# A change to a kernel

A Trainium2 kernel in Tile. Each change is traced through the code before it is run; then its result is given, and at the end why.

## The inputs

From the reference program:

~~~python
kernel_name = 'mk_adj_preln_d2_adj_256_86b661'
~~~

The reference program's inputs, by name, type and shape:

~~~text
x: float32 [3327, 256]
adj: float32 [3327, 3327]
L0_gnn_weight: float32 [256, 256]
L0_gnn_weight_u: float32 [4, 64, 1]
L0_gnn_weight_v: float32 [4, 64, 1]
L0_gnn_bias: float32 [1, 256]
L0_gnn_proj_w: float32 [256, 256]
L0_gnn_proj_b: float32 [256]
L1_gnn_W1: float32 [64, 256]
L1_gnn_W2: float32 [64, 64]
L1_gnn_W3: float32 [64, 256]
L1_gnn_U1: float32 [2, 256, 256]
L1_gnn_U2: float32 [2, 256, 256]
L1_gnn_ln_g: float32 [256]
L1_gnn_ln_b: float32 [256]
~~~

## The kernel

This version passes the check below. Parts that the changes do not touch are left out, as marked.

~~~python
from contextlib import ExitStack
import numpy as np
import concourse.bass as bass
import concourse.tile as tile
from concourse import mybir
from concourse.masks import make_identity
from concourse._compat import with_exitstack
FP = mybir.dt.float32
FR = mybir.dt.float32r
F8 = mybir.dt.float8e4
BF = mybir.dt.bfloat16
U32 = mybir.dt.uint32
AF = mybir.ActivationFunctionType
ALU = mybir.AluOpType
AX = mybir.AxisListType
PSUM = bass.MemoryType.PSUM
DRAM = bass.MemoryType.DRAM
P = 128
D = 256
DC = D // P
H = 4
O = D // H
QP = 32
DA = 64
STEPS = 2
SLOPE = 0.2
# ... lines 27 to 38 left out
WINDOW = 16
# ... lines 40 to 65 left out
):
    nc = tc.nc
    N = x.shape[0]
    NT = (N + P - 1) // P
    NF = N // P
    NG = (NT + 3) // 4
    BLOCKS = ((0, 6), (6, 14), (14, 22), (22, NT))
    SPREADS = ((0, 4), (4, 6), (6, 10), (10, 14), (14, 18), (18, 22), (22, NT))
    WIDE = max(t1 - t0 for t0, t1 in BLOCKS)
# ... lines 75 to 78 left out
    def rows(i):
        return min(P, N - i * P)
    const = ctx.enter_context(tc.tile_pool(name="const", bufs=1))
    small = ctx.enter_context(tc.tile_pool(name="small", bufs=3))
    dram = ctx.enter_context(tc.tile_pool(name="dram", bufs=1, space=DRAM))
# ... lines 84 to 92 left out
    adj_r = dram.tile([N, N], FP, name="adj_r")
# ... lines 94 to 120 left out
    def move_rows(queue, dst, src, pn):
        for p0, p1 in ((0, pn // 16 * 16), (pn // 16 * 16, pn)):
            if p0 < p1:
                queue.dma_start(out=dst[p0:p1], in_=src[p0:p1])
    def row_of(pool, src, name, queue=nc.sync, tag=None, bufs=None):
        t = pool.tile([P, D], FP, tag=tag or name, name=name, **({"bufs": bufs} if bufs else {}))
        queue.dma_start(out=t, in_=src.partition_broadcast(P))
        return t
# ... lines 129 to 140 left out
    def hi_and_lo(qk, p, i, s):
        pn, at = rows(i), centres[:, s : s + 1]
# ... lines 143 to 151 left out
        pn = rows(i)
# ... lines 153 to 167 left out
    def new_keys(pool):
        k_sb = pool.tile([2 * DA, N + 1], FR, tag="k_sb", name="k_sb")
        return k_sb, small.tile([2 * DA, 2], FP, tag="mean", name="mean")
# ... lines 171 to 181 left out
    def load_graph(pool, s):
        xf = new_graph(pool)
        for g0, g1 in SPREADS:
            if s == 0:
                ones_of_graph(xf, g0, g1)
            for t0, t1 in ((g0, min(g1, NF)), (max(g0, NF), g1)):
                if t0 < t1:
                    b, c = block_of(t0)
                    n0, n1 = t0 * P, min(t1 * P, N)
                    p = min(P, n1 - n0)
                    for v in range(2):
                        move_rows(
                            nc.gpsimd,
                            xf[b][:, c : c + t1 - t0, v * DX : v * DX + D].bitcast(FP),
# ... lines 196 to 204 stand in the diff
            nc.sync.dma_start(
                out=keys[0][v * DA : (v + 1) * DA, n0:n1].bitcast(FP), in_=qk_d[s][v, DA:, n0:n1]
            )
    def take_keys(keys, qk, i):
        for v in range(2):
            nc.sync.dma_start(
                out=keys[0][v * DA : (v + 1) * DA, i * P : i * P + rows(i)].bitcast(FP),
                in_=qk[DA:, v, : rows(i)].bitcast(FP),
            )
    def mean_of_keys(keys, s, part):
# ... lines 215 to 229 stand in the diff
    rdeg = const.tile([P, NT], FP, name="rdeg")
    consts = const.tile([P, 6], FP, name="consts")
    root, unroot, euler, minus1 = (consts[:, j : j + 1] for j in range(4))
    far = consts[:, 4:]
    for j, v in enumerate((ROOT, -ROOT, float(np.e), -1.0, FAR, -FAR)):
        nc.gpsimd.memset(consts[:, j : j + 1], v)
    sure = const.tile([P, STEPS * NT, 3], FP, name="sure")
    nc.gpsimd.memset(sure, 1.0)
    kept = ctx.enter_context(ExitStack())
    right = kept.enter_context(tc.tile_pool(name="right", bufs=1, side="right"))
    pq = right
# ... lines 241 to 253 stand in the diff
            if g0 < min(g1, NF):
                nc.sync.dma_start(
                    out=res[:, g0 : min(g1, NF), :],
                    in_=x[g0 * P : min(g1, NF) * P, :].rearrange("(t p) d -> p t d", p=P),
                )
            if NF < g1:
                move_rows(nc.sync, res[:, NF, :], x[NF * P :, :], rows(NF))
# ... lines 261 to 268 left out
        badd = row_of(p0, bias, "badd", nc.gpsimd)
        pb = row_of(pa, proj_b, "pb", nc.gpsimd, tag="xu")
        for g0 in range(8, NT, 4):
            load_x(g0, min(g0 + 4, NT))
        w1_sb = p0.tile([P, DC, DA], FP, name="w1_sb")
        nc.scalar.dma_start(out=w1_sb, in_=w1t.rearrange("(c p) a -> p c a", p=P))
# ... lines 275 to 281 stand in the diff
        rs = p0.tile([P, NT], FP, name="rs")
        nmr = p0.tile([P, NT], FP, name="nmr")
        wuv = p0.tile([P, DC, 2, H], FP, name="wuv")
        def stats(g0):
# ... lines 286 to 291 left out
            g.tensor_scalar(rs[:, n], mv[:, n, 1], EPS, None, ALU.add)
            g.tensor_tensor(rs[:, n], rs[:, n], mhalf.to_broadcast([P, g1 - g0]), ALU.pow)
            g.tensor_tensor(nmr[:, n], mv[:, n, 0], rs[:, n], ALU.mult)
# ... lines 295 to 301 stand in the diff
        def turn(i, k):
            hn = normed.pop(i)
            pt = bank(k, [P, 512])
            for c in range(DC):
# ... lines 306 to 312 stand in the diff
            hT, pt = turned.pop(i)
            f1, f2, pw = pt[:, D : D + H], pt[:H, D + H : D + H + P], bank(k, [P, 2, D])
            for c in range(DC):
                nc.tensor.matmul(f1, hT[:, c], wuv[:, c, 0], start=(c == 0), stop=(c == DC - 1))
            for c in range(DC):
                nc.tensor.matmul(f2, wuv[:, c, 1], hT[:, c], start=(c == 0), stop=(c == DC - 1))
# ... lines 319 to 331 stand in the diff
            nc.sync.dma_start(
                out=f2_d[:, n0:n1], in_=ef.rearrange("h t n -> h (t n)")[:, : n1 - n0]
            )
            b, c = block_of(t0)
            for h in range(H):
                nc.sync.dma_start(
                    out=xf0[b][:, c : c + t1 - t0, h * P : (h + 1) * P].bitcast(FP),
                    in_=f2_d[h, n0:n1].partition_broadcast(P).rearrange("q (t n) -> q t n", n=P),
                )
        def take(i):
            pw = made.pop(i)
            nc.vector.tensor_tensor(
                sup[:, i].rearrange("p (h o) -> p h o", h=H),
                pw[:, 0].rearrange("p (h o) -> p h o", h=H),
                eas[:, i].unsqueeze(2).to_broadcast([P, H, O]), ALU.mult,
            )
# ... lines 348 to 353 stand in the diff
            def divide(r, k):
                r.pt = bank(k, [P, HP + 1, P])
                for v in range(HP + 1):
                    nc.tensor.transpose(
                        r.pt[: r.pn, v, :], r.ot[:, v, r.t0 : r.t0 + r.pn], ident
                    )
            def normalize(r):
                pn, i, pt = r.pn, r.i, r.pt
# ... lines 362 to 368 stand in the diff
                    nc.vector.scalar_tensor_tensor(
                        x1[:pn, hs], pt[:pn, h // 2, q0 : q0 + O], rden[:pn, h : h + 1],
                        res[:pn, i, hs], ALU.mult, ALU.add,
                    )
                move_rows(nc.sync, x1_d[r.n0 : r.n0 + pn], x1, pn)
                r.x1 = x1
                st = small.tile([P, 6], FP, tag="ln_st", name="ln_st")
                nc.vector.bn_stats(st[:pn], x1[:pn])
                m = small.tile([P, 4], FP, tag="ln_m", name="ln_m")
                nc.vector.bn_aggr(m[:pn, :2], st[:pn])
                g = nc.gpsimd
                g.tensor_scalar(m[:pn, 2:3], m[:pn, 1:2], EPS, None, ALU.add)
                g.tensor_tensor(m[:pn, 2:3], m[:pn, 2:3], mhalf[:pn], ALU.pow)
                g.tensor_scalar(m[:pn, 3:], m[:pn, :1], -1.0, m[:pn, 2:3], ALU.mult, ALU.mult)
                r.m = m
            def relu(r):
                pn, i, m = r.pn, r.i, r.m
                nc.scalar.activation(
                    res[:pn, i], r.x1[:pn], AF.Relu, bias=m[:pn, 3:], scale=m[:pn, 2:3]
                )
            def store(r):
                move_rows(nc.sync, h_d[r.n0 : r.n0 + r.pn], res[:, r.i], r.pn)
            def output(r):
                r.normalize()
                r.relu()
                r.store()
            def turn(r, k):
                pn, hn = r.pn, res[:, r.i]
                pt = bank(k, [P, DC, P])
                for c in range(DC):
# ... lines 399 to 405 stand in the diff
                pq = bank(k, [P, P])
                for c in range(DC):
                    nc.tensor.matmul(
                        pq[:, :pn], wqk[:, c, :], r.hT[:, c, :pn],
                        start=(c == 0), stop=(c == DC - 1),
                    )
                r.qk = pa.tile([P, 2, P], FR, tag="qk", name="qk", bufs=4)
                r.split = hi_and_lo(r.qk, pq, r.i, 0)
                if r.i:
                    next(r.split)
            def take_keys(r):
                for _ in r.split:
                    pass
                pn, n0 = r.pn, r.n0
                take_keys(keys, r.qk, r.i)
            def store_keys(r):
                pn, n0 = r.pn, r.n0
                nc.sync.dma_start(
                    out=qk_d[0][:, :, n0 : n0 + pn].rearrange("v a n -> a v n"),
                    in_=r.qk[:, :, :pn].bitcast(FP),
                )
            def graph(r, k):
                pn, i = r.pn, r.i
                r.pu = pu = bank(k, [P, 2, D])
                for c in range(DC):
                    nc.tensor.matmul(
                        pu[:pn], r.hT[:, c, :pn], ug[:, c], start=(c == 0), stop=(c == DC - 1)
                    )
                b, c = block_of(i)
                nc.scalar.copy(xf0[b][:pn, c, :D], pu[:pn, 0])
                xu = pa.tile([P, D], FP, tag="xu", name="xu")
                nc.scalar.copy(xu[:pn], pu[:pn, 1])
                move_rows(nc.sync, p_d[r.n0 : r.n0 + pn], xu, pn)
            def take_graph(r):
                pn, n0, i = r.pn, r.n0, r.i
                b, c = block_of(i)
                xc = xf0[b][:, c]
                nc.vector.tensor_tensor(
                    xc[:pn, DX:], r.pu[:pn, 0], xc[:pn, :D].bitcast(FP), ALU.subtract
                )
                ones_of_graph(xf0, i, i + 1)
                for v in range(2):
                    move_rows(
# ... lines 449 to 455 stand in the diff
        for i in (0, 1):
# ... lines 457 to 463 stand in the diff
                )
        nc.vector.tensor_add(badd, badd, pb)
        turn(0, 6)
        for i in range(AHEAD):
            if i % 2 == 0:
                stats(i + 4)
            normalize(i + 2)
# ... lines 471 to 477 stand in the diff
        nc.scalar.copy(w1n, pt[:DA])
        pt = bank(2, [P, DC, DA])
        for c in range(DC):
            nc.tensor.matmul(pt[:, c, :], w1n[:, c, :], w2_sb, start=True, stop=True)
        nc.scalar.copy(wqk[:, :, :DA], pt)
# ... lines 483 to 489 stand in the diff
                nc.vector.scalar_tensor_tensor(o, cb, cf[:pj, j, h : h + 1], a, ALU.max, ALU.mult)
        def sum_features(accs, j, p):
            pj = rows(j)
            for m, acc in enumerate(accs[p]):
                mn = min(512, cn - 512 * m)
# ... lines 495 to 500 left out
        def sum_weights(accs, j):
            pj = rows(j)
            for m, acc in enumerate(accs[HP]):
                mn = min(512, cn - 512 * m)
                for h in range(H):
                    nc.tensor.matmul(
                        acc[h * QP : (h + 1) * QP, :mn],
                        eas[:pj, j, h : h + 1].to_broadcast([pj, QP]),
                        ws[h][:pj, 512 * m : 512 * m + mn], start=(j == 0), stop=(j == NT - 1),
                    )
        ats = {}
# ... lines 512 to 518 stand in the diff
        NB = len(BLOCKS)
        order = [(b, j) for b in range(NB) for j in range(NT)]
        for b, j in order[:3]:
            load_adj(b, j)
        on_pe, on_dve = {}, {}
        for step, (b, j) in enumerate(order):
            c0 = BLOCKS[b][0] * P
            cn = min(BLOCKS[b][1] * P, N) - c0
            if j == 0:
                ws = {}
                half = range((cn + 511) // 512)
                accs = [[bank(len(half) * p + m, [P, 512]) for m in half] for p in range(HP + 1)]
            at = ats.pop((b, j))
# ... lines 532 to 556 left out
            if j < NT - 1:
                continue
            if b == 0:
                ug = p0.tile([P, DC, 2, D], FP, tag="by", name="ug")
                for n in range(STEPS):
                    nc.sync.dma_start(
# ... lines 563 to 569 stand in the diff
                    nc.scalar.copy(ot[:, p, 512 * m : 512 * m + mn], acc[:, :mn])
            outs = [Out(c0 // P + t, ot, t * P) for t in range((cn + P - 1) // P)]
            if b < NB - 1:
                last = b == NB - 2
                for k, r in enumerate(outs):
# ... lines 575 to 584 left out
                    for when, f in (
                        (a + 1, r.output),
                        (a + (5 if last else 4), lambda r=r: (r.take_keys(), r.store_keys())),
                        (g + 1, r.take_graph),
                    ):
                        on_dve.setdefault(when, []).append(f)
        assert not on_pe
# ... lines 592 to 621 stand in the diff
                n0, n1 = t0 * P, min(t1 * P, N)
                p = min(P, n1 - n0)
# ... lines 624 to 650 stand in the diff
                todo.insert(0, (ident_r[:pn, :pn], i))
            for n, (w, c) in enumerate(todo):
                begin, end = g == 0 and n == 0, g == NG - 1 and n == len(todo) - 1
                b, at = block_of(c)
                xc = xf[b][: rows(c), at]
# ... lines 656 to 659 left out
        def add():
# ... lines 661 to 667 left out
        def high():
            nc.scalar.copy(hl[:pn, 0], ad[:pn])
        def low():
# ... lines 671 to 673 left out
        if s < STEPS - 1:
            hl = pw.tile([P, 2, D], FR, tag="hl", name="hl", bufs=1)
# ... lines 676 to 678 left out
    class Rows:
        def __init__(r, i, s):
            r.i, r.s, r.pn, r.n0 = i, s, rows(i), i * P
        def queries(r):
# ... lines 683 to 689 left out
        def logits(r, k_sb, *pieces):
            pn = r.pn
            for p in pieces:
                m0 = p * 512
                mn = min(512, N + 1 - m0)
                r.pg[p] = ps.tile([P, 512], FP, tag="lg", name="pg", bufs=3)
                for v in range(2):
                    nc.tensor.matmul(
                        r.pg[p][:pn, :mn], r.q[:, v, :pn], k_sb[:, m0 : m0 + mn],
                        start=(v == 0), stop=(v == 1),
                    )
# ... lines 701 to 707 stand in the diff
        def exp(r):
            pn = r.pn
            sc = small.tile([P, 13], FP, tag="sc", name="sc", bufs=4)
            nmu, r.cx, r.cu, r.c2, r.ssum, r.tgt, *r.guesses, r.step, r.per_g = (
                sc[:, j : j + 1] for j in range(13)
            )
# ... lines 714 to 720 stand in the diff
        def guess(r):
            pn, g = r.pn, nc.gpsimd
            l2, rs, sw, a0, m = (t[:pn] for t in r.guesses)
            ssum, tgt, step, per_g = r.ssum[:pn], r.tgt[:pn], r.step[:pn], r.per_g[:pn]
            r.ends = small.tile([P, 2, 2], FP, tag="ends", name="ends", bufs=4)
            r.at = small.tile([P, 5], FP, tag="at", name="at", bufs=4)
            at = r.at[:pn, 4:]
            g.tensor_scalar(a0, ssum, 1.0 / N, None, ALU.mult)
            g.tensor_tensor(l2, a0, root[:pn], ALU.pow)
            g.tensor_tensor(rs, a0, unroot[:pn], ALU.pow)
            g.tensor_tensor(l2, l2, rs, ALU.subtract)
            g.tensor_scalar(l2, l2, 1.0 / ROOT, 1e-3, ALU.mult, ALU.max)
            g.tensor_tensor(rs, l2, mhalf[:pn], ALU.pow)
            g.tensor_tensor(a0, l2, rs, ALU.mult)
            g.tensor_scalar(a0, a0, PHI_P, l2, ALU.mult, ALU.add)
            g.tensor_tensor(at, r.cx[:pn], a0, ALU.subtract)
            g.tensor_scalar(tgt, ssum, TOP_P, None, ALU.mult)
            g.tensor_scalar(sw, rs, ssum, FAR * DENS, ALU.mult, ALU.mult)
            g.tensor_tensor(a0, r.c2[:pn], at, ALU.subtract)
            g.tensor_tensor(a0, euler[:pn], a0, ALU.pow)
            g.tensor_tensor(m, sw, minus1[:pn], ALU.pow)
            g.tensor_scalar(m, m, FAR, None, ALU.mult)
            g.tensor_scalar(per_g, a0, m, -1.0, ALU.mult, ALU.mult)
            g.tensor_scalar(a0, a0, -BELOW[0] / half, tgt, ALU.mult, ALU.add)
            g.tensor_scalar(step, a0, m, at, ALU.mult, ALU.add)
            g.tensor_tensor(r.ends[:pn, 0, :1], tgt, sw, ALU.add)
            g.tensor_tensor(r.ends[:pn, 1, :1], tgt, sw, ALU.subtract)
            for j in (0, 2):
                g.tensor_scalar(r.at[:pn, j : j + 1], ssum, TOP_P * (1 - MARGIN), None, ALU.mult)
        def aim(r, j):
# ... lines 751 to 754 left out
            for by in (BELOW[j],) if j < PROBES - 1 else (BELOW[j], NEAR):
                aim = small.tile([P, 1], FP, tag="aim", name="aim")
                nc.scalar.activation(
                    aim[:pn], r.ea[:pn], AF.Identity, bias=r.tgt[:pn], scale=-by / half
                )
                r.aims.append(aim)
# ... lines 761 to 767 stand in the diff
            )
        def go_on(r):
            pn = r.pn
            nc.scalar.activation(r.g[:pn], r.g[:pn], AF.Copy, scale=half)
            nc.scalar.activation(
                r.at[:pn, 4:], r.g[:pn], AF.Identity, bias=r.step[:pn], scale=r.per_g[:pn]
            )
        def narrow(r, j):
# ... lines 776 to 803 left out
        def threshold(r):
# ... lines 805 to 808 left out
        def low(r):
# ... lines 810 to 814 left out
        def largest(r):
# ... lines 816 to 819 left out
        def last_kept(r):
# ... lines 821 to 833 left out
            ends = small.tile([P, 2, WINDOW], FP, tag="vends", name="vends", bufs=1)
# ... lines 835 to 842 left out
        def make_sure(r):
# ... lines 844 to 850 left out
        def keep(r):
            pn, e = r.pn, r.e[: r.pn]
            kept = small.tile([P, 1], FP, tag="kept", name="kept")
# ... lines 854 to 858 left out
        def transpose(r, *groups):
            for g in groups:
                if g == 0:
                    r.pt, r.wt = {}, {}
                r.pt[g] = ps.tile([P, 4, P], FP, tag="tr", name="pt")
                for j, c in enumerate(range(4 * g, min(4 * g + 4, NT))):
                    nc.tensor.transpose(
                        r.pt[g][: rows(c), j, : r.pn], r.e[: r.pn, c * P : c * P + rows(c)],
                        ident[: r.pn, : r.pn],
                    )
# ... lines 869 to 875 stand in the diff
                    mc = rows(NF)
                    copy(wt[:mc, nf, : r.pn], pt[:mc, nf, : r.pn])
        def product(r, xa, *groups):
            for g in groups:
                if g == 0:
                    r.acc = ps.tile([P, D], FP, tag="acca", name="acca", bufs=1)
                wt = r.wt.pop(g)
# ... lines 883 to 887 left out
        def load_sum(r):
# ... lines 889 to 891 left out
            r.x1 = pw.tile([P, D], FP, tag="y_or_x1", name="x1", bufs=1)
            move_rows(nc.sync, r.x1, x1_d[r.n0 : r.n0 + pn], pn)
        def scale(r):
# ... lines 895 to 903 left out
        def features_t(r):
            r.ft = ps.tile([P, DC, P], FP, tag="lg", name="pt", bufs=3)
# ... lines 906 to 909 left out
        def copy_features_t(r):
            r.xaT = pw.tile([P, DC, P], FP, tag="xaT", name="xaT", bufs=1)
            nc.scalar.copy(r.xaT[:, :, : r.pn], r.ft[:, :, : r.pn])
        def query(r, keys):
            r.qk = queries_and_keys(r.xaT, r.i, r.s + 1, "lg", keys)
            next(r.qk)
        def small_products(r, u_sb):
            r.pz = ps.tile([P, 2, D], FP, tag="lg", name="pz", bufs=3)
# ... lines 918 to 922 left out
        def store_features(r):
# ... lines 924 to 926 left out
        def store_sum(r, xa):
# ... lines 928 to 940 left out
    def general_cut(i, s, k_sb, pows):
        r = Rows(i, s)
        pn = r.pn
# ... lines 944 to 980 left out
        above, lim, ties, kept = col("above"), col("lim"), col("ties"), col("kept")
# ... lines 982 to 998 left out
        nc.vector.reciprocal(r.rk[:pn], kept[:pn])
        return r
    NP = (N + 1 + 511) // 512
    assert NP == 7 and NG == 7
    WT = 3
    ADJ = 3
# ... lines 1005 to 1024 stand in the diff
            a.probe d.low_part b.threshold m.logits.4 c.transpose.4 ends.dve m3.queries
            m.evict.v.3 c.copy_transposed.s.3 a.go_on d.small_products b.low ends.act
            c.transpose.5 m.evict.s.4 c.product.1 m.logits.5 a.aim.1 a.probe d.store_features
            ends.dve c.product.2 m.evict.v.5 m.logits.6 c.copy_transposed.s.4
            c.copy_transposed.s.5 c.product.3 c.product.4 d.store_sum a.narrow.1 c.transpose.6
            b.largest graph m2.logits.0 graph c.product.5 graph m.evict.s.6 a.aim.2 a.probe
# ... lines 1031 to 1048 left out
        (
# ... lines 1050 to 1078 left out
            a.narrow.1 m.evict.v.5 c.copy_transposed.s.3 c.load_sum m2.logits.1 m.exp
            m2.evict.s.0 m.evict.v.2 a.narrow.3 c.product.1 c.transpose.4 c.copy_transposed.s.4
            c.transpose.5 c.product.2 c.transpose.6 m2.logits.2 a.go_on graph m.logits.3 graph
            c.product.3 c.copy_transposed.s.5 c.product.4 m2.logits.0 b.make_sure a.probe graph
            m2.evict.s.1 a.aim.2 c.product.5 b.keep c.copy_transposed.s.6 a.aim.3 c.product.6
            a.probe ends.dve c.scale a.probe c.norm c.store_output m.logits.5
# ... lines 1085 to 1092 stand in the diff
    def parts(s, n):
        if n in PARTS[s]:
            return PARTS[s][n]
# ... lines 1096 to 1105 stand in the diff
                tiles[s, i] = Rows(i, s)
                tiles[s, i].queries()
# ... lines 1108 to 1114 stand in the diff
        def filler(share):
            nonlocal due, filled
            due += share
            while due >= 1.0 - 1e-6:
                due -= 1.0
                filled = next(graphs, "all") == "all"
# ... lines 1121 to 1123 left out
        copies = {"v": nc.vector.tensor_copy, "s": nc.scalar.copy}
        def do(r, what, args):
# ... lines 1126 to 1134 left out
            elif what == "small_products":
                f(u_sb)
            elif what == "query":
                f(next_keys if r.i >= EARLY else None)
            elif what in ("high", "low_part"):
# ... lines 1140 to 1153 stand in the diff
                        xa = right.tile([P, NT, D], FP, tag="xa", name="xa")
                if n == NT and not end:
                    while not filled:
                        filler(1.0)
                    while graph_ends:
                        end_graph(graph_ends[0][0])
# ... lines 1160 to 1184 left out
            if not end:
                keys = next_keys
                new_tile(s + 1, 1)
        filler(1.0)
        assert filled and not graph_ends
        in_traced_order(first_traced)
# ... lines 1191 to 1196 stand in the diff
        nc.vector.tensor_scalar(sure, sure, 0.0, None, ALU.is_gt)
        found = small.tile([P, 1], FP, tag="found", name="found")
        nc.vector.tensor_reduce(found, sure.rearrange("p t v -> p (t v)"), AX.X, ALU.min)
# ... lines 1200 to 1205 left out
        with tc.If(lost_v > 0):
            for s in range(STEPS):
                with ExitStack() as st:
                    pc = st.enter_context(tc.tile_pool(name=f"gc{s}", bufs=1))
                    pw = st.enter_context(tc.tile_pool(name=f"gw{s}", bufs=1))
                    pq = pw
# ... lines 1212 to 1219 stand in the diff
                    xa = pc.tile([P, NT, D], FP, name="xa")
                    for g in range(NG):
                        load_nodes(xa, s, g)
# ... lines 1223 to 1229 stand in the diff
                        for g in range(NG):
                            r.transpose(g)
                            r.copy_transposed(nc.scalar.copy, g)
                            r.product(xa, g)
                        if s == STEPS - 1:
# ... lines 1235 to 1249 left out
def kernel(**inputs):
# ... lines 1251 to 1276 left out
    for name, v in laid.items():
        v = _np.ascontiguousarray(v)
        arrays[f"in_{name}_dram"] = v
        args.append(nc.dram_tensor(f"in_{name}_dram", v.shape, _mybir.dt.from_np(v.dtype), kind="ExternalInput").ap())
    for i, (shape, dtype) in enumerate(_OUTS):
        dt = _mybir.dt.from_np(_np.dtype(dtype))
        args.append(nc.dram_tensor(f"out_{i}_dram", shape, dt, kind="ExternalOutput").ap())
# ... lines 1284 to 1288 left out
~~~

## The check

Each version is built for the chip and then run in the instruction-level simulator with its race detector on. The run must end, and the outputs must be finite and agree with the reference within bounds. A version can fail by a data race, a semaphore race, a deadlock, NaN or inf, wrong values, a read of memory that it has not written, or a refusal by the build. The simulator fills memory that was never written with NaN and refuses most reads of bytes that still belong to an earlier tile. Tile gives a tile its slot at its first write; tiles of one tag take their slots in the order in which the code first writes them, while other ready work may be reordered; a deadlock over slots is found when the kernel is built.

## Change 1, to the kernel above

~~~diff
--- before.py
+++ after.py
@@ -196,9 +196,9 @@
                             xf_d[s][n0:n1, v].rearrange("(t p) d -> p t d", p=p), p,
                         )
         return xf
+    KEY_PARTS = ((0, BLOCKS[-1][0] - 2, NT - 1, NT), (0, NT - 2, NT))
     def part_of_keys(s, part):
-        n = (EARLY if s else BLOCKS[-1][0] - 2) * P
-        return ((0, n), (n, N))[part]
+        return tuple(min(t * P, N) for t in KEY_PARTS[s][part : part + 2])
     def load_keys(keys, s, part):
         n0, n1 = part_of_keys(s, part)
         for v in range(2):
@@ -215,15 +215,16 @@
         k_sb, mean = keys
         n0, n1 = part_of_keys(s, part)
         nc.vector.tensor_reduce(
-            mean[:, part : part + 1], k_sb[:, n0:n1].bitcast(FP), AX.X, ALU.add
+            mean[:, min(part, 1) : min(part, 1) + 1], k_sb[:, n0:n1].bitcast(FP), AX.X, ALU.add
         )
-        if part == 1:
+        if part == len(KEY_PARTS[s]) - 2:
             nc.vector.tensor_scalar(
                 k_sb[:, N:], mean[:, :1], mean[:, 1:], 1.0 / N, ALU.add, ALU.mult
             )
+        elif part:
+            nc.vector.tensor_add(mean[:, :1], mean[:, :1], mean[:, 1:])
     EARLY = NT - 2
-    def load_u(pool):
-        u_sb = pool.tile([P, DC, 2, D], FP, name="u_sb")
+    def load_u(u_sb):
         for n in range(STEPS):
             nc.sync.dma_start(out=u_sb[:, :, n, :], in_=u2t[n].rearrange("(c p) j -> p c j", p=P))
         return u_sb
@@ -241,13 +242,50 @@
     res = right.tile([P, NT, D], FP, tag="xa", name="res")
     xf0 = new_graph(right)
     keys = new_keys(right)
+    lgs = [right.tile([P, N + 1], FP, name=f"lg{k}") for k in range(2)]
+    sup = right.tile([P, NT, D], FP, name="sup")
+    both = sup.rearrange("p t d -> p (t d)")
+    at4 = right.tile([P, 4, WIDE * P], FP, name="at4")
+    flat = at4.rearrange("p k n -> p (k n)")
+    adjt = right.tile([P, 3, 4, P], FR, name="adjt")
+    slots = {
+        "lg": lgs + [None],
+        "e": [both[:, k * (N + 1) : k * (N + 1) + N] for k in range(2)] + [None],
+        "adjt": [adjt[:, k] for k in range(3)],
+        "wt": [
+            flat[:, k * 4 * P : (k + 1) * 4 * P].rearrange("p (c n) -> p c n", c=4)
+            for k in range(3)
+        ],
+        "junk": [flat[:, 12 * P : 12 * P + (N + 3) // 4].bitcast(F8)[:, :N]],
+        "ad": [flat[:, 28 * P : 28 * P + D]],
+        "u_sb": [
+            flat[:, 20 * P : 20 * P + 4 * D].rearrange("p (c v d) -> p c v d", c=DC, v=2)
+        ],
+    }
+    turns = {}
+    def buffer(tag, shape, dtype, bufs):
+        if tag in slots:
+            turns[tag] = k = (turns.get(tag, -1) + 1) % len(slots[tag])
+            if slots[tag][k] is not None:
+                return slots[tag][k]
+            bufs = 1
+        return pw.tile(shape, dtype, tag=tag, name=tag, bufs=bufs)
+    banks = kept.enter_context(tc.tile_pool(name="banks", bufs=1, space=PSUM))
+    def bank(k, shape):
+        return banks.tile(shape, FP, tag=f"b{k}", name="pt")
+    class Banks:
+        OF = {"lg": (0, 1, 2), "accr": (3, 4), "tr": (5, 6), "acca": (7,)}
+        def __init__(b):
+            b.next = dict.fromkeys(b.OF, -1)
+        def tile(b, shape, dtype, tag, name, bufs=None):
+            b.next[tag] = k = (b.next[tag] + 1) % len(b.OF[tag])
+            return bank(b.OF[tag][k], shape)
+    ps = Banks()
     first_traced = len(nc.cur_bb.bb.instructions)
-    with ExitStack() as l0:
+    l0 = kept.enter_context(ExitStack())
+    if True:
         p0 = l0.enter_context(tc.tile_pool(name="p0", bufs=1))
         pa = l0.enter_context(tc.tile_pool(name="pa", bufs=2))
-        ps = l0.enter_context(tc.tile_pool(name="ps1", bufs=1, space=PSUM))
-        def bank(k, shape):
-            return ps.tile(shape, FP, tag=f"b{k}", name="pt")
         if NF < NT:
             nc.gpsimd.memset(res[:, NF, :], 0.0)
         def load_x(g0, g1):
@@ -275,7 +313,16 @@
         w2_sb = p0.tile([DA, DA], FP, name="w2_sb")
         nc.scalar.dma_start(out=w2_sb, in_=w2t)
         nc.scalar.dma_start(out=wqk[:, :, DA:], in_=w3t.rearrange("(c p) a -> p c a", p=P))
-        sup = p0.tile([P, NT, D], FP, name="sup")
+        HP = H // 2
+        spare = [t[:, 3 * WIDE * P : 3 * WIDE * P + D] for t in lgs]
+        weights = [t[:, k * WIDE * P : (k + 1) * WIDE * P] for t in lgs for k in range(3)]
+        weights.append(p0.tile([P, WIDE * P], FP, name="w"))
+        rows_of_adj = [at4[:, k] for k in range(4)]
+        ot = p0.tile([P, HP + 1, WIDE * P], FP, name="ot")
+        ef = ot[:H, 0, : 4 * P].rearrange("h (t n) -> h t n", t=4)
+        def turn_of(views):
+            views.append(views.pop(0))
+            return views[-1]
         cf = p0.tile([P, NT, H], FP, name="cf")
         eas = p0.tile([P, NT, H], FP, name="eas")
         mv = p0.tile([P, NT, 2], FP, name="mv")
@@ -295,7 +342,7 @@
             g.tensor_scalar(nmr[:, n], nmr[:, n], -1.0, None, ALU.mult)
         normed, turned, made = {}, {}, {}
         def normalize(i):
-            normed[i] = hn = pa.tile([P, D], FP, tag="x1", name="hn")
+            normed[i] = hn = turn_of(spare)
             nc.scalar.activation(
                 hn, res[:, i, :], AF.Relu, bias=nmr[:, i : i + 1], scale=rs[:, i : i + 1]
             )
@@ -306,7 +353,7 @@
                 nc.tensor.transpose(
                     pt[:, c * P : (c + 1) * P], hn[:, c * P : (c + 1) * P], ident
                 )
-            hT = pa.tile([P, DC, P], FP, tag="hT", name="hT", bufs=4)
+            hT = hts[i % 2]
             nc.scalar.copy(hT, pt[:, :D].rearrange("p (c n) -> p c n", c=DC))
             turned[i] = hT, pt
         def features(i, k):
@@ -319,13 +366,11 @@
             for c in range(DC):
                 nc.tensor.matmul(pw, hT[:, c], wcat[:, c], start=(c == 0), stop=(c == DC - 1))
             t0, t1 = next(s for s in SPREADS if s[0] <= i < s[1])
-            if i == t0:
-                made["ef"] = pa.tile([H, 4, P], FP, tag="ef", name="ef", bufs=1)
             nc.scalar.activation(eas[:, i], f1, AF.Exp, scale=SLOPE)
             nc.scalar.activation(cf[:, i], f1, AF.Exp, scale=1.0 - SLOPE)
-            nc.scalar.activation(made["ef"][:, i - t0], f2, AF.Exp, scale=SLOPE - 1.0)
+            nc.scalar.activation(ef[:, i - t0], f2, AF.Exp, scale=SLOPE - 1.0)
             if i == t1 - 1:
-                spread(t0, t1, made["ef"])
+                spread(t0, t1, ef)
             made[i] = pw
         def spread(t0, t1, ef):
             n0, n1 = t0 * P, t1 * P
@@ -348,6 +393,11 @@
             t = pa.tile([P, D], FP, tag="xu", name="t")
             nc.vector.tensor_add(t, pw[:, 1], res[:, i])
             nc.vector.tensor_add(res[:, i], t, badd)
+        hts = [p0.tile([P, DC, P], FP, name=f"hT{k}") for k in range(2)]
+        hts += [
+            at4[:, k, WIDE * P // 2 : WIDE * P // 2 + D].rearrange("p (c n) -> p c n", c=DC)
+            for k in range(2)
+        ]
         class Out:
             def __init__(r, i, ot, t0):
                 r.i, r.pn, r.n0, r.ot, r.t0 = i, rows(i), i * P, ot, t0
@@ -362,7 +412,7 @@
                 rden = small.tile([P, H], FP, tag="rden", name="rden")
                 nc.vector.tensor_scalar(rden[:pn], pt[:pn, HP, ::QP], 1.0 / BIG, None, ALU.max)
                 nc.vector.reciprocal(rden[:pn], rden[:pn])
-                x1 = pa.tile([P, D], FP, tag="x1", name="x1")
+                x1 = turn_of(spare)
                 for h in range(H):
                     hs = slice(h * O, (h + 1) * O)
                     q0 = (h % 2) * O
@@ -399,7 +449,7 @@
                     nc.tensor.transpose(
                         pt[:, c, :pn], hn[:pn, c * P : (c + 1) * P], ident[:pn, :pn]
                     )
-                r.hT = pa.tile([P, DC, P], FP, tag="hT", name="hT", bufs=4)
+                r.hT = hts[r.i - BLOCKS[-1][0] if r.i >= BLOCKS[-1][0] else r.i % 2]
                 nc.scalar.copy(r.hT[:, :, :pn], pt[:, :, :pn])
             def keys(r, k):
                 pn = r.pn
@@ -449,7 +499,6 @@
                         nc.sync, xf_d[0][n0 : n0 + pn, v], xc[:, v * DX : v * DX + D].bitcast(FP), pn
                     )
         CH = WIDE * P
-        HP = H // 2
         AHEAD = 8
         for i in (0, 2):
             stats(i)
@@ -457,7 +506,7 @@
             normalize(i)
         for c in range(DC):
             for v, row in enumerate((u_row, v_row)):
-                t = pa.tile([P, D], FP, tag="x1", name="wx")
+                t = turn_of(spare)
                 nc.vector.tensor_mul(t, wcat[:, c, 0, :], row)
                 nc.vector.tensor_reduce(
                     wuv[:, c, v], t.rearrange("p (h o) -> p h o", h=H), AX.X, ALU.add
@@ -471,7 +520,7 @@
             turn(i + 1, (6, 4)[(i + 1) % 2])
             features(i, (7, 5)[i % 2])
             take(i)
-        w1n = p0.tile([DA, DC, P], FP, name="w1n")
+        w1n = ot[:DA, 1, : DC * P].rearrange("a (c n) -> a c n", c=DC)
         pt = bank(2, [P, DC, P])
         for c in range(DC):
             nc.tensor.transpose(pt[:DA, c, :], w1_sb[:, c, :], ident)
@@ -483,7 +532,7 @@
         def weigh(j, at, b, cn, *heads):
             pj = rows(j)
             for h in heads:
-                ws[h] = w = pa.tile([P, CH], FP, tag="w", name="w", bufs=7)
+                ws[h] = w = turn_of(weights)
                 cw = -(-cn // P) * P
                 cb = xf0[b][:pj, :, h * P : (h + 1) * P].bitcast(FP)
                 a, o = (t[:pj, :cw].rearrange("p (t n) -> p t n", n=P) for t in (at, w))
@@ -512,7 +561,7 @@
         def load_adj(b, j):
             c0, pj = BLOCKS[b][0] * P, rows(j)
             cn = min(BLOCKS[b][1] * P, N) - c0
-            ats[b, j] = at = pa.tile([P, CH], FP, tag="at", name="at", bufs=4)
+            ats[b, j] = at = turn_of(rows_of_adj)
             if cn % P:
                 nc.gpsimd.memset(at[:, cn : -(-cn // P) * P], 0.0)
             move_rows(nc.sync, at[:, :cn], adj_t[j * P : j * P + pj, c0 : c0 + cn], pj)
@@ -563,7 +612,6 @@
                         out=ug[:, :, n, :],
                         in_=u1t[STEPS - 1 - n].rearrange("(c p) j -> p c j", p=P),
                     )
-            ot = pa.tile([P, HP + 1, CH], FP, tag="ot", name="ot", bufs=1)
             for p in range(HP + 1):
                 for m, acc in enumerate(accs[p]):
                     mn = min(512, cn - 512 * m)
@@ -592,30 +640,6 @@
         for k in sorted(on_dve):
             for f in on_dve.pop(k):
                 f()
-        mean_of_keys(keys, 0, 0)
-        n = len(outs)
-        free = [3, 4, 5, 6, 7, 0, 1, 2]
-        for k, r in enumerate(outs):
-            r.divide(free[k])
-        for k in range(n + 2):
-            if k < n:
-                outs[k].normalize()
-            if 0 <= k - 2:
-                outs[k - 2].keys(free[k - 2])
-            if k < n:
-                outs[k].relu()
-            if 0 <= k - 2:
-                outs[k - 2].take_keys()
-            if 0 <= k - 1 < n:
-                outs[k - 1].turn(free[n + k - 1])
-        for k, r in enumerate(outs):
-            r.graph(free[n + k])
-            r.take_graph()
-            r.store_keys()
-            r.store()
-    pl = ctx.enter_context(tc.tile_pool(name="pl", bufs=1))
-    lng = row_of(pl, ln_g, "lng")
-    lnb = row_of(pl, ln_b, "lnb")
     def load_nodes(xa, s, g):
         for t0, t1 in ((4 * g, min(4 * g + 4, NF)), (max(4 * g, NF), min(4 * g + 4, NT))):
             if t0 < t1:
@@ -624,27 +648,39 @@
                 move_rows(
                     nc.sync, xa[:, t0:t1], xa_d[s][n0:n1].rearrange("(t p) d -> p t d", p=p), p
                 )
-    def graph(i, s, xf, ends):
+    def load_part(i, g):
+        pn, n0, c0 = rows(i), i * P, 4 * g
+        a = buffer("adjt", [P, 4, P], FR, ADJ)
+        cn = min(4, NT - c0)
+        nf = min(cn, NF - c0)
+        nc.sync.dma_start(
+            out=a[:, :nf, :pn].bitcast(FP),
+            in_=adj_r[c0 * P : (c0 + nf) * P, n0 : n0 + pn].rearrange("(c p) n -> p c n", p=P),
+        )
+        if nf < cn:
+            move_rows(
+                nc.sync, a[:, nf, :pn].bitcast(FP), adj_r[NF * P :, n0 : n0 + pn], rows(NF)
+            )
+        return a
+    loaded = []
+    def part_of_adj(s, i, g, ahead):
+        k = (s * NT + i) * NG + g
+        while len(loaded) <= min(k + ahead, STEPS * NT * NG - 1):
+            m = len(loaded)
+            loaded.append(load_part(m // NG % NT, m % NG))
+        return loaded[k]
+    def graph(i, s, xf, ends, ahead):
         pn, n0 = rows(i), i * P
         acc = ps.tile([P, DX], FP, tag="accr", name="accr")
         dx = D if s else DX
         for g in range(NG):
             c0 = 4 * g
-            a = pw.tile([P, 4, P], FR, tag="adjt", name="adjt", bufs=ADJ)
             cn = min(4, NT - c0)
-            nf = min(cn, NF - c0)
-            nc.sync.dma_start(
-                out=a[:, :nf, :pn].bitcast(FP),
-                in_=adj_r[c0 * P : (c0 + nf) * P, n0 : n0 + pn].rearrange("(c p) n -> p c n", p=P),
-            )
-            if nf < cn:
-                move_rows(
-                    nc.sync, a[:, nf, :pn].bitcast(FP), adj_r[NF * P :, n0 : n0 + pn], rows(NF)
-                )
+            a = load_part(i, g) if ahead is None else part_of_adj(s, i, g, ahead)
             if g == 3:
                 while ends:
                     ends.pop(0)[1]()
-                ad = pw.tile([P, D], FP, tag="ad", name="ad", bufs=1)
+                ad = buffer("ad", [P, D], FP, 1)
                 move_rows(nc.sync, ad, (z_d if s else p_d)[n0 : n0 + pn], pn)
             todo = [(a[: rows(c0 + j), j, :pn], c0 + j) for j in range(cn)]
             if g == 0:
@@ -701,7 +737,7 @@
         def evict(r, copy, *pieces):
             for p in pieces:
                 if p == 0:
-                    r.lg = pw.tile([P, N + 1], FP, tag="lg", name="lg", bufs=3)
+                    r.lg = buffer("lg", [P, N + 1], FP, 3)
                 m0 = p * 512
                 mn = min(512, N + 1 - m0)
                 copy(r.lg[: r.pn, m0 : m0 + mn], r.pg.pop(p)[: r.pn, :mn])
@@ -714,7 +750,7 @@
             nc.scalar.activation(nmu[:pn], r.lg[:pn, N:], AF.Copy, scale=-1.0)
             for c, v in ((r.cx, EXP_END), (r.cu, EXP_END + CLEAR), (r.c2, EXP_END / 2)):
                 nc.gpsimd.tensor_scalar(c[:pn], nmu[:pn], v, None, ALU.add)
-            r.e = pw.tile([P, N], FP, tag="e", name="e", bufs=3)
+            r.e = buffer("e", [P, N], FP, 3)
             nc.scalar.activation(
                 r.e[:pn], r.lg[:pn, :N], AF.Exp, bias=nmu[:pn], accum_out=r.ssum[:pn]
             )
@@ -761,7 +797,7 @@
         def probe(r):
             pn = r.pn
             r.g = small.tile([P, 1], FP, tag="g", name="g")
-            junk = pw.tile([P, N], F8, tag="junk", name="junk", bufs=1)
+            junk = buffer("junk", [P, N], F8, 1)
             nc.scalar.activation(
                 junk[:pn], r.lg[:pn, :N], AF.Exp, bias=r.at[:pn, 4:], accum_out=r.g[:pn],
                 saturate=False,
@@ -869,7 +905,7 @@
         def copy_transposed(r, copy, *groups):
             for g in groups:
                 pt = r.pt.pop(g)
-                r.wt[g] = wt = pw.tile([P, 4, P], FP, tag="wt", name="wt", bufs=WT)
+                r.wt[g] = wt = buffer("wt", [P, 4, P], FP, WT)
                 nf = min(4, NF - 4 * g)
                 copy(wt[:, :nf, : r.pn], pt[:, :nf, : r.pn])
                 if nf < 4 and 4 * g + nf < NT:
@@ -1005,20 +1041,7 @@
     ROLES = {"m3": -3, "m2": -2, "m": -1, "a": 0, "b": 1, "c": 2, "d": 3}
     PLANS = (
         (
-            """
-            c.product.4 c.query ends.dve a.probe ends.dve m.logits.3 b.threshold m.logits.4
-            c.product.3 ends.act m.evict.v.2 m.evict.s.4 m.evict.v.3 m.logits.5
-            c.copy_transposed.v.5 a.go_on d.store_sum a.aim.1 d.high m.logits.6 c.product.5
-            graph b.low a.probe c.transpose.1 graph m.evict.v.6 c.transpose.4
-            c.copy_transposed.s.4 d.small_products c.product.2 m.evict.v.5 m.exp a.narrow.1
-            m2.logits.0 graph c.transpose.2 c.product.0 a.aim.2 c.product.6 graph graph
-            b.largest m2.logits.1 c.scale c.copy_transposed.v.2 a.probe d.store_features
-            m2.evict.s.0 b.last_kept m2.logits.2 c.transpose.6 c.transpose.3 graph a.narrow.2
-            d.low_part b.keep c.copy_transposed.v.3 c.product.1 c.copy_transposed.v.0
-            m2.evict.v.1 c.copy_features_t m.guess c.features_t a.aim.3 m3.queries a.probe
-            c.transpose.0 a.narrow.3 c.copy_transposed.s.1 b.make_sure c.copy_transposed.v.6
-            graph c.transpose.5
-            """,
+            "",
             """
             m.evict.v.2 c.transpose.0 c.transpose.1 m.logits.3 d.high c.copy_transposed.s.0
             c.transpose.2 c.product.0 c.copy_transposed.v.1 c.transpose.3 c.copy_transposed.v.2
@@ -1085,8 +1108,24 @@
             """,
         ),
     )
+    FILL = (
+        """
+        graph a.probe a.go_on m2.logits.0 graph m2.logits.1 graph m2.evict.v.0 graph
+        m2.evict.v.1 m2.logits.2 graph a.aim.1 a.probe m2.logits.3 m2.evict.v.2 graph
+        ends.dve m2.evict.s.3 ends.act ends.dve m2.logits.4 m2.logits.5 a.narrow.1 graph
+        m2.evict.v.4 graph a.aim.2 a.probe graph m2.evict.s.5 m2.logits.6 a.narrow.2 graph
+        m2.evict.v.6 graph a.aim.3 a.probe graph m2.exp a.narrow.3 graph m2.guess
+        m3.queries graph ends.dve ends.act ends.dve
+        """,
+        """
+        b.threshold graph b.low a.probe a.go_on graph a.aim.1 graph a.probe graph b.largest
+        graph m2.logits.0 a.narrow.1 m2.evict.s.0 graph a.aim.2 a.probe m2.logits.1
+        b.last_kept graph b.keep m2.logits.2 m2.evict.s.1 graph a.narrow.2 b.make_sure
+        m3.queries graph ends.dve ends.act ends.dve a.aim.3 a.probe graph a.narrow.3
+        """,
+    )
     PARTS = (
-        {-3: 0, -2: 0, -1: 3, 0: 7, 1: 8},
+        {-3: 0, -2: 0, -1: 3, 0: 15, 1: 10},
         {-3: 0, -2: 0, -1: 6, 0: 10, 1: 7},
     )
     LAST = (NT, NT - 1)
@@ -1096,10 +1135,6 @@
         even = (NG * NT - sum(PARTS[s].values())) / (LAST[s] - 2)
         return even if n < LAST[s] else 0.0
     with ExitStack() as fast:
-        ps = fast.enter_context(tc.tile_pool(name="ps2", bufs=2, space=PSUM))
-        px = fast.enter_context(tc.tile_pool(name="px", bufs=1))
-        u_sb = load_u(px)
-        pw = fast.enter_context(tc.tile_pool(name="pw", bufs=2))
         tiles = {}
         def new_tile(s, i):
             if (s, i) not in tiles:
@@ -1108,7 +1143,7 @@
         graph_ends = []
         def parts_of_graph(s, xf):
             for i in range(NT):
-                yield from graph(i, s, xf, graph_ends)
+                yield from graph(i, s, xf, graph_ends, 2)
         graphs, filled = parts_of_graph(0, xf0), False
         due = 0.0
         xa = res
@@ -1140,14 +1175,84 @@
                 next(r.qk)
             else:
                 f(*map(int, args))
+        def end_of_layer_0():
+            first, second = (new_tile(0, i) or tiles[0, i] for i in (0, 1))
+            part_of_adj(0, 0, 0, 2)
+            def logits(r, p, engine=None):
+                r.logits(keys[0], p)
+                if engine:
+                    r.evict(copies[engine], p)
+            mean_of_keys(keys, 0, 0)
+            for k, r in enumerate(outs):
+                r.divide((5, 6, 7, 3)[k])
+            outs[0].normalize()
+            for p in range(3):
+                logits(first, p, "s")
+            outs[1].normalize()
+            outs[0].relu()
+            for p in (3, 4):
+                logits(first, p)
+            first.evict(copies["s"], 3)
+            outs[0].turn(4)
+            first.evict(copies["s"], 4)
+            outs[2].normalize()
+            outs[1].relu()
+            outs[0].keys(4)
+            outs[1].turn(5)
+            outs[3].normalize()
+            outs[0].take_keys()
+            logits(second, 0, "v")
+            for k in (2, 3):
+                outs[k].relu()
+                outs[k - 1].keys(3 + k)
+                outs[k].turn(4 + k)
+                outs[k - 1].take_keys()
+                logits(second, k - 1, "v")
+            outs[3].keys(7)
+            outs[3].take_keys()
+            outs[0].graph(4)
+            logits(first, 5, "s")
+            outs[1].graph(5)
+            for part in (1, 2):
+                mean_of_keys(keys, 0, part)
+            logits(first, 6, "v")
+            first.exp()
+            for k in (0, 1):
+                outs[k].take_graph()
+            first.guess()
+            logits(second, 3, "v")
+            outs[2].graph(6)
+            logits(second, 4, "s")
+            logits(second, 5, "v")
+            outs[3].graph(7)
+            logits(second, 6, "v")
+            second.exp()
+            for k in (2, 3):
+                outs[k].take_graph()
+            filler(PARTS[0][-1])
+            second.guess()
+            for r in outs:
+                r.store_keys()
+                r.store()
+            new_tile(0, 2)
+        end_of_layer_0()
+        l0.close()
+        pw = fast.enter_context(tc.tile_pool(name="pw", bufs=2))
         for s in range(STEPS):
             end = s == STEPS - 1
             plans = [[t.split(".") for t in p.split()] for p in PLANS[s]]
-            for n in range(-3, NT + 3):
+            for n in range(-2 if s else 0, NT + 3):
                 plan = plans[0 if n < 2 else 1 if n < NT else 2]
+                if not s and n < 2:
+                    plan = [t.split(".") for t in FILL[n].split()]
+                if not s and n == 1:
+                    u_sb = load_u(slots["u_sb"][0])
+                if s and n == 1:
+                    ln = pw.tile([P, 2, D], FP, tag="hl", name="ln", bufs=1)
+                    lng, lnb = ln[:, 0], ln[:, 1]
+                    for t, src in ((lng, ln_g), (lnb, ln_b)):
+                        nc.sync.dma_start(out=t, in_=src.partition_broadcast(P))
                 fills = sum(t == ["graph"] for t in plan)
-                if s and n == -3:
-                    continue
                 if n == -1:
                     mean_of_keys(keys, s, 1)
                     if s:
@@ -1191,6 +1296,7 @@
     kept.close()
     with ExitStack() as gen:
         ps = gen.enter_context(tc.tile_pool(name="ps3", bufs=2, space=PSUM))
+        slots.clear()
         pf = ps.tile([1, 1], FP, tag="lg", name="pf", bufs=3)
         ones = small.tile([P, 1], FP, tag="ones", name="ones")
         nc.vector.memset(ones, 1.0)
@@ -1212,8 +1318,10 @@
                     pows = pc.tile([P, MANT], FP, name="pows")
                     for m in range(MANT):
                         nc.vector.memset(pows[:, m : m + 1], 2.0 ** -(m + 1))
-                    keys, u_sb = new_keys(pc), load_u(pc)
-                    for part in (0, 1):
+                    keys = new_keys(pc)
+                    lng, lnb = row_of(pc, ln_g, "lng"), row_of(pc, ln_b, "lnb")
+                    u_sb = load_u(pc.tile([P, DC, 2, D], FP, name="u_sb"))
+                    for part in range(len(KEY_PARTS[s]) - 1):
                         load_keys(keys, s, part)
                         mean_of_keys(keys, s, part)
                     xf = load_graph(pc, s)
@@ -1223,7 +1331,7 @@
                     for i in range(NT):
                         r = general_cut(i, s, keys[0], pows)
                         ends = []
-                        for _ in graph(i, s, xf, ends):
+                        for _ in graph(i, s, xf, ends, None):
                             pass
                         for _, end in ends:
                             end()
~~~

### Trace

1. Hunks in order.
- `KEY_PARTS`: three key ranges for s=0, two for s=1; `mean` columns 0 and 1; `load_u` takes a tile.
- Right pool: `lgs` (2), `sup`, `at4`, `adjt`; `slots`/`buffer`; PSUM pool `banks` (b0..b7) with a `Banks` ring; `l0` stays open under `kept`.
- Layer 0: `spare`, `weights` (7 views), `rows_of_adj` (4), one `ot`, `ef` inside `ot`, `turn_of`.
- `hn`, `x1`, `wx`: tag "x1" of `pa` (bufs=2) becomes `turn_of(spare)`. `hT` becomes `hts`. `w1n`, `w`, `at` become views.
- Old tail of layer 0 removed; `load_part`/`part_of_adj` prefetch added; `lg`, `e`, `junk`, `wt`, `ad`, `adjt` through `buffer`.
- `FILL`, `PARTS`, `end_of_layer_0`, loop start, late `ln` load, general path with `slots.clear()`.

2. Sizes. `NG == 7`, `NP == 7` and the four `outs` indexed in the new tail give NT=26 and WIDE=8. `spare` slices 3072:3328 of N+1 columns, so a full D=256 needs N of at least 3327, and the input's N=3327 gives rows(25)=127. `sup` has 6656 columns; `e` views are 0..3326 and 3328..6654, which fit. `flat` has 4096: wt 0..1535, junk 1536..2367, u_sb 2560..3583, ad 3584..3839. These are disjoint from each other.

3. Mean. `KEY_PARTS[0]` = (0,20,25,26), giving ranges 0:2560, 2560:3200, 3200:3327. Part 0 fills column 0. Part 1 fills column 1, and `elif part` adds it to column 0. Part 2 refills column 1 and the final `tensor_scalar` sums both. Each key counts once. For s=1, part 1 is the last. In `end_of_layer_0`, parts 1 and 2 follow `outs[3].take_keys()` and piece 6 follows the mean. Pieces 0..4 read only columns below 2560. This closes.

4. Banks in the new tail. Divides take 5,6,7,3. First's pieces 0..4 take 0,1,2,0,1, each evicted before reuse. `outs[0].turn(4)` copies to hT before `outs[0].keys(4)`; bank 5 is retaken after `outs[0].normalize()`, 6 and 7 after the second and third normalize. `outs[0].graph(4)` follows its `take_keys`. The accr ring starts at bank 3, already read by `outs[3].normalize()`. No old bank tile is read after its successor's write.

5. Adjacency prefetch. `part_of_adj(0,0,0,2)` fills slots 0,1,2 with parts 0,1,2. At k=1, part 3 goes to slot 0, after k=0's matmuls were traced. At a middle k, slots hold k..k+2; at the end the `min` stops loading. Three slots suffice.

6. `weights` and `rows_of_adj`: 7 and 4 views replace bufs=7 and bufs=4. But a pool tile and a fixed view differ. A new pool tile has its own identity, and its first write is held until the old tile's readers are done, wherever they stand in the code. A view of one persistent tile carries plain program-order dependencies: a reader gets the last write traced before it. So every `turn_of` site needs its last reader traced before the view comes round. For `rows_of_adj`, `order[:3]` is loaded ahead and each step pops one; the refill line is left out. Not decided here.

7. `spare` has two views; call them A (`lgs[0]`) and B (`lgs[1]`). Does every use finish in code order before its view returns? The first trips, as printed:
- `for i in (0, 1):` `normalize(i)`: `normed[0]` = A, `normed[1]` = B.
- `for c in range(DC)`, `for v, row in enumerate((u_row, v_row))`: `t = turn_of(spare)` four times: A, B, A, B. Each is written by `nc.vector.tensor_mul(t, wcat[:, c, 0, :], row)`.
- Only then `turn(0, 6)`, which does `hn = normed.pop(i)` and transposes A.

`views.append(views.pop(0))` with `return views[-1]` confirms the alternation for length 2.

8. Following A: Relu of tile 0, then wcat[:,0,0]*u_row, then wcat[:,1,0]*u_row. `turn(0, 6)` transposes the last product. In the first loop trip (i=0), `normalize(2)` takes A after turn(0). Then `turn(1, 4)` reads B, which holds wcat[:,1,0]*v_row and not tile 1's Relu. Tile dependencies order all of this (write after write, then read), so no access is unordered; the order kept is the wrong one. Nothing between the loop and `turn(0, 6)` rewrites A or B: only `nc.vector.tensor_add(badd, badd, pb)` stands there.

9. Why the earlier form worked: `wx` came from tag "x1", so its first write waited for `hn` 0 to be released by turn(0)'s transposes on TensorE, which depend on no `wx`. Likewise the second `wx` waited for turn(1). The values survived by tile identity, which the views do not have.

10. Later trips. At i=1, `normalize(3)` takes B after turn(1); turn(2) reads A with tile 2. At i=7, `normalize(9)` takes B, and turn(8) reads A. From tile 2 on, the rotation is correct. `wuv` is also correct, since each product is reduced before its view returns. Damage: hT of tiles 0 and 1, hence `eas`, `cf`, `ef`, `pw` for 256 nodes.

11. Does it reach the output? `take(0)` writes `sup[:, 0]` and adds pw[:,1] into `res[:, 0]`; `sum_features` spreads `sup` to all neighbours, and x1 and h follow. The stray values are products of weights, finite and of ordinary size, so no NaN is implied. The memory was written and belongs to the same tile, so no stale-tile refusal either.

12. `hts`: for the ahead loop, turn(i+1) uses the other parity and features(i) follows. For block outs the two p0 views serve i%2; the step numbers of turn, keys and graph are left out, so this stays open. For the last block, at4 rows 0 and 1 at columns 512..767 lie past cn=511 padded to 512. No clash.

13. `ef` and `w1n` lie in `ot` rows 0 and 1, and `ot` is filled only at block ends. The w1n matmuls stand before the block loop. Features beyond tile 7 are placed in lines left out.

14. FILL. n=0 runs tile 2's pieces 0..6, exp and guess, and tile 0's probes; n=1 runs `b` on tile 0, `a` on tile 1, and pieces 0..2 of tile 3, which the steady plan continues at `m.evict.v.2`. `u_sb` loads at n=1, ahead of its users. Outside the general path, `buffer` needs `pw` only for the third lg and e, after `pw` opens.

15. Weighing. The certain fault is in steps 7 and 8: on every schedule turn(0) and turn(1) transpose weight products instead of the first two node tiles. The `hts` lifetimes and the space total are unproven. Neither race, deadlock nor NaN follows from the printed lines. The forecast is finite outputs that disagree with the reference.

Verdict before the run: it gives wrong values (chance of passing: 4 in 100).

### Result

The version produced NaN or inf.

~~~text
NonfiniteError: t_15541 has 1 nonfinite elements, 0.78125%
~~~

## Trying a fix

Steps 7 and 8 found the likely source. The message's 0.78125% is 1 element of 128, so t_15541 is likely a per-partition column computed downstream of the two lost node tiles; its line is not printed. The `wx` products need storage apart from the pending `spare` views.

~~~diff
--- before.py
+++ after.py
@@ -507,5 +507,5 @@
         for c in range(DC):
             for v, row in enumerate((u_row, v_row)):
-                t = turn_of(spare)
+                t = turn_of(weights)[:, :D]
                 nc.vector.tensor_mul(t, wcat[:, c, 0, :], row)
                 nc.vector.tensor_reduce(
~~~

The four products now use the first 256 columns of four `weights` views, which lie apart from `spare` and are not needed until `weigh`. Thus `turn(0, 6)` and the next turn read the normalized nodes. No space is added. The main risk is that wrong but finite node values did not cause the nonfinite column, and that a fault in unprinted lifetimes, such as those of `hts`, remains. Chance of passing: 50 in 100.

The patched version passed the check.

The run confirms that giving the `wx` products storage apart from `spare` removes the fault; the patched version was not run on a chip. The patch cures it and keeps both the rotating views and the overlap. It moves the rotation of `weights` on by four, and `weigh` still gets a view back only after seven calls. The run does not show which value became nonfinite, and the lifetimes of `hts` were not tested alone.

## Why change 1 failed

The deciding rule comes from the code: a view of a persistent tile has no identity of its own, so a reader gets the last write traced before it. In the passing kernel, tag "x1" with two slots made each `wx` a new tile: the first two waited for the two `hn` tiles to be released, and the later two for the earlier `wx` tiles.

A chip would get the same wrong activations, since the overwrite is ordered; whether it would also reach NaN or inf is not run.

The trace in hindsight. Steps 7 to 9 found the cause. Step 11 went wrong: "The stray values are products of weights, finite and of ordinary size, so no NaN is implied." It judged the size of the values entering layer 0, followed them only as far as x1 and h, and did not go on into the search over the logits. `probe` takes an exponential with `bias=r.at[:pn, 4:]`, a position that `guess` sets, and `guess` itself raises `euler` to `a0` and `sw` to `minus1`. Finite inputs can leave the range where such exponentials and powers stay finite. Since the patched version passed with only the storage of the `wx` products changed, the nonfinite value came from that overwrite, though the exact operation is not pinned.

NaN or inf therefore had to be ranked against wrong values. The size of the spoiled logits depends on weights not printed, so certainty was not available, but step 15's "Neither race, deadlock nor NaN follows" closed the question without a test. The numbers in steps 2, 5, 10 and 12 hold.

To carry over. When pool tiles become rotating views of one persistent tile, count every call of the rotation between each write and its last reader. When stale data is found, follow it through later exponentials and powers before choosing between wrong values and NaN or inf.
